# A change to a kernel

A Trainium2 kernel in raw Bass. Each change is traced through the code before it is run; then its result is given, and at the end why.

## The inputs

From the reference program:

~~~python
kernel_name = 'mk_seq_preln_d1_jaxref_r8_9956cf'
_drawn_inputs = setup_inputs
def setup_inputs(seed: int=0):
    np.random.seed(seed)
    _w = jnp.asarray
    def _L0_attn_setup():
        import jax, jax.numpy as jnp
        import numpy as np
        NUM_HEADS = 16
        EPS = 1e-06
        def _split_heads(t, h):
            b, s, d = t.shape
            return t.reshape(b, s, h, d // h).transpose(0, 2, 1, 3)
        key = jax.random.key(seed)
        ks = jax.random.split(key, 6)
        b, s, d = (4, 512, 128)
        scale = 1.0 / np.sqrt(d)
        return {'x': jax.random.normal(ks[0], (b, s, d), dtype=jnp.float32), 'wq': jax.random.normal(ks[1], (d, d), dtype=jnp.float32) * scale, 'wk': jax.random.normal(ks[2], (d, d), dtype=jnp.float32) * scale, 'wv': jax.random.normal(ks[3], (d, d), dtype=jnp.float32) * scale, 'wo': jax.random.normal(ks[4], (d, d), dtype=jnp.float32) * scale, 'bo': jnp.zeros((d,), dtype=jnp.float32)}
    _L0_attn_in = _L0_attn_setup()
    def _L0_ffn_setup():
        import jax, jax.numpy as jnp
        import numpy as np
        D_MODEL = 128
        N_EXPERTS = 16
        TOP_K = 2
        EXPERT_DIM = 128
        SHARED_DIM = 256
        B, T = (2, 128)
        key = jax.random.key(seed)
        ks = jax.random.split(key, 7)
        std = 0.02
        return {'x': jax.random.normal(ks[0], (B, T, D_MODEL), dtype=jnp.float32), 'router_w': jax.random.normal(ks[1], (N_EXPERTS, D_MODEL), dtype=jnp.float32) * std, 'gate_up_w': jax.random.normal(ks[2], (N_EXPERTS, D_MODEL, 2 * EXPERT_DIM), dtype=jnp.float32) * std, 'down_w': jax.random.normal(ks[3], (N_EXPERTS, EXPERT_DIM, D_MODEL), dtype=jnp.float32) * std, 'shared_gate_w': jax.random.normal(ks[4], (SHARED_DIM, D_MODEL), dtype=jnp.float32) * std, 'shared_up_w': jax.random.normal(ks[5], (SHARED_DIM, D_MODEL), dtype=jnp.float32) * std, 'shared_down_w': jax.random.normal(ks[6], (D_MODEL, SHARED_DIM), dtype=jnp.float32) * std}
    _L0_ffn_in = _L0_ffn_setup()
    _d = {'L0_attn_x': _L0_attn_in['x'], 'L0_attn_wq': _L0_attn_in['wq'], 'L0_attn_wk': _L0_attn_in['wk'], 'L0_attn_wv': _L0_attn_in['wv'], 'L0_attn_wo': _L0_attn_in['wo'], 'L0_attn_bo': _L0_attn_in['bo'], 'L0_ffn_router_w': _L0_ffn_in['router_w'], 'L0_ffn_gate_up_w': _L0_ffn_in['gate_up_w'], 'L0_ffn_down_w': _L0_ffn_in['down_w'], 'L0_ffn_shared_gate_w': _L0_ffn_in['shared_gate_w'], 'L0_ffn_shared_up_w': _L0_ffn_in['shared_up_w'], 'L0_ffn_shared_down_w': _L0_ffn_in['shared_down_w']}
    _x0 = _d['L0_attn_x']
    _d['L0_attn_x'] = jax.random.normal(jax.random.fold_in(jax.random.key(seed), 1), (16, 256, 128), dtype=_x0.dtype)
    del _x0
    return _d
def setup_inputs(seed=0):
    import zlib
    import numpy as np
    out = dict(_drawn_inputs(seed))
    spreads = {'L0_attn_bo': (0.0, 0.1)}
    factors = {'L0_attn_wq': 3.425,
     'L0_ffn_router_w': 8.0,
     'L0_ffn_gate_up_w': 8.0,
     'L0_ffn_down_w': 8.0,
     'L0_ffn_shared_gate_w': 6.899,
     'L0_ffn_shared_up_w': 6.837,
     'L0_ffn_shared_down_w': 6.81}
    for name, (base, spread) in spreads.items():
        noise = np.random.default_rng([zlib.crc32(name.encode()), seed]).standard_normal(out[name].shape)
        drawn = base * np.exp(spread * noise) if base else spread * noise
        out[name] = jnp.asarray(drawn.astype(out[name].dtype))
    for name, factor in factors.items():
        out[name] = (out[name] * factor).astype(out[name].dtype)
    return out
~~~

## The kernel

This version passes the check below. Parts that the changes do not touch are left out, as marked.

~~~python
import concourse.bass as bass
from concourse import mybir
from contextlib import ExitStack
P = 128
D = 128
HEADS = 16
HD = D // HEADS
BATCHES, SEQ = 16, 256
TOKENS = BATCHES * SEQ
EXPERTS, TOP_K = 16, 2
EXP_DIM = 128
SHARED = 256
LN_EPS, ATT_EPS = 1e-5, 1e-6
QUAD = 4
QTOK = QUAD * P
NQ = TOKENS // QTOK
# ... lines 17 to 44 stand in the diff
F_SG = EXPERTS * F_EXP
F_SU = F_SG + SHARED
# ... lines 47 to 53 stand in the diff
    x_v = x.rearrange("(q b p j) c -> q p b (j c)", b=SPQ, p=P, j=2)
    out_v = out.rearrange("(q b p j) c -> q p b (j c)", b=SPQ, p=P, j=2)
    with ExitStack() as ctx:
        def sb(name, shape, dt=F32):
            return ctx.enter_context(nc.sbuf_tensor(name, shape, dt))
        def pb(name, shape):
            return ctx.enter_context(nc.psum_tensor(name, shape, F32))
        def sem(name):
            return ctx.enter_context(nc.semaphore(name))
        routed = nc.dram_tensor("routed", ((EXPERTS + 1) * REGION, ROW), F32, kind="Internal").ap()
        results = nc.dram_tensor("results", (PAIRS, D), F32, kind="Internal").ap()
        res_v = results.rearrange("(q b p j k) c -> q p b (j k c)", b=SPQ, p=P, j=2, k=TOP_K)
        X = sb("X", [P, NQ * QTOK])
        X1 = sb("X1", [P, NQ * QTOK])
        ZT = sb("ZT", [P, NQ * QTOK])
        WA = sb("WA", [P, W_ALL])
        WF = sb("WF", [P, F_ALL])
        CN = sb("CN", [P, C_ALL])
# ... lines 72 to 75 left out
        ones = sb("ones", [P, P], BF16)
        tri = sb("tri", [P, P], BF16)
        eps = sb("eps", [P, 1])
        ident = CN[:, C_IDENT:C_IDENT + P]
# ... lines 80 to 82 left out
        ZB = sb("ZB", [P, NQ * QUAD * TOP_K * ROW])
        Z = ZB[:, :].rearrange("p (q t k r) -> p q t k r", q=NQ, t=QUAD, k=TOP_K)
# ... lines 85 to 88 left out
        rq = sb("rq", [P, QTOK])
        eq = sb("eq", [P, QTOK])
# ... lines 91 to 104 left out
        top_i = sb("top_i", [P, QUAD, 8], U32)
# ... lines 106 to 108 left out
        chosen_all = sb("chosen_all", [P, EXPERTS], BF16)
        slot = sb("slot", [P, QUAD, EXPERTS])
        slot_k = sb("slot_k", [P, QUAD, TOP_K, EXPERTS])
# ... lines 112 to 135 stand in the diff
        pKV = pb("pKV", [P, 2, 256])
        pN = pb("pN", [P, QUAD, 256])
        pZ = pb("pZ", [P, 512])
        pO = pN[:, 0:2, :].rearrange("p a c -> p (a c)")
# ... lines 140 to 146 stand in the diff
        pSU = [pN[:, 0:2, :].rearrange("p a c -> p (a c)"), pN[:, 2:4, :].rearrange("p a c -> p (a c)")]
        pSD = pAT[:, 0:2 * D]
# ... lines 149 to 155 stand in the diff
        c_ln, c_y, c_n1, c_n2 = sem("c_ln"), sem("c_y"), sem("c_n1"), sem("c_n2")
        a_T, a_xT, a_q, a_kv = sem("a_T"), sem("a_xT"), sem("a_q"), sem("a_kv")
        a_rk, a_ek, a_rq, a_eq, a_v = sem("a_rk"), sem("a_ek"), sem("a_rq"), sem("a_eq"), sem("a_v")
        a_kf, a_qf = sem("a_kf"), sem("a_qf")
        b_kv, b_mask, b_num = sem("b_kv"), sem("b_mask"), sem("b_num")
        b_den, b_rden, b_att = sem("b_den"), sem("b_rden"), sem("b_att")
        b_T, b_aT, b_wo = sem("b_T"), sem("b_aT"), sem("b_wo")
        c_x1, c_stats, c_aggr, c_rstd = sem("c_x1"), sem("c_stats"), sem("c_aggr"), sem("c_rstd")
        c_z, c_zdup, c_T, c_zT = sem("c_z"), sem("c_zdup"), sem("c_T"), sem("c_zT")
        c_lg, c_top, c_idx = sem("c_lg"), sem("c_top"), sem("c_idx")
        c_oh, c_ch, c_rank, c_chq, c_cha = sem("c_oh"), sem("c_ch"), sem("c_rank"), sem("c_chq"), sem("c_cha")
# ... lines 167 to 179 stand in the diff
        def wait(eng, semaphore, count):
            if not isinstance(count, int) or count > 0:
                eng.wait_ge(semaphore, count)
        def quad(t, q):
            return t[:, bass.ds(q * QTOK, QTOK)]
# ... lines 185 to 187 left out
            return q if q < 2 else q // 2 + 1
        def wait_apart(eng, semaphore, count):
            eng.wait_ge(semaphore, count)
# ... lines 191 to 204 stand in the diff
            for q in range(NQ):
                sp.dma_start(quad(X, q).rearrange("p (b f) -> p b f", b=SPQ), x_v[q]).then_inc(s_x[q], 16)
# ... lines 207 to 234 stand in the diff
        def _(pool):
            for q in range(NQ):
                pool.wait_ge(c_rows, q + 1)
                pool.wait_ge(c_pay, q + 1)
                wait_apart(pool, c_zdup, q + 1)
                for t in range(QUAD):
                    for k in range(TOP_K):
# ... lines 242 to 257 stand in the diff
            act.dma_start(WA[:, :], w_att).then_inc(s_wa, 16)
            act.dma_start(TOK[:, :], tokid).then_inc(s_tok, 16)
            def rstd(mv, rs, aggr, ln, y, q, tiles=range(QUAD)):
# ... lines 261 to 264 left out
                nc.scalar.activation(rs[:, 1, t], rs[:, 0, t], ACT.Exp, scale=-0.5).then_inc(y, 1)
            act.preload_act_table_set("natural_log_exp_and_others")
            def norm1(q):
                act.wait_ge(a_shift, unit_of(q) + 1)
                wait(act, a_T, q - 1)
                for t in range(QUAD):
                    i = nc.scalar.activation(XN[:, q % 2, t, :], X[:, bass.ds(q * QTOK + t * D, D)], ACT.Identity,
                                             bias=a_rs[:, 5, bass.ds(q * QUAD + t, 1)],
                                             scale=a_rs[:, 4, bass.ds(q * QUAD + t, 1)])
                i.then_inc(a_norm, 1)
            def tokens_t(q):
                act.wait_ge(a_T, q + 1)
                wait(act, a_q, q - 1)
                nc.scalar.copy(XNT[:, q % 2, :], pT[:, :]).then_inc(a_xT, 1)
            def step(s):
                this, att_, last, coming = has(s, 0), has(s, 1), has(s, 2), has(s, -1)
# ... lines 281 to 284 left out
                if this:
                    act.wait_ge(a_kv, s + 1)
                    nc.scalar.activation(rk[:, :, :], pKVN[:, :, 0:D], ACT.Relu, scale=-1.0).then_inc(a_rk, 1)
                    wait(act, b_kv, s - 1)
                    nc.scalar.copy(V[:, s % 2, :, 0:D], pKVN[:, :, D:2 * D]).then_inc(a_v, 1)
                    act.wait_ge(a_rk, s + 1)
                    wait(act, a_kf, s)
                    nc.scalar.activation(ek[:, :, :], rk[:, :, :], ACT.Exp, scale=-1.0).then_inc(a_ek, 1)
                    act.wait_ge(a_q, s + 1)
                    nc.scalar.activation(rq[:, :], pQ[:, :], ACT.Relu, scale=-1.0).then_inc(a_rq, 1)
                if last:
                    act.wait_ge(c_T, s - 1)
                    nc.scalar.copy(quad(ZT, s - 2), pZ[:, :]).then_inc(c_zT, 1)
                if this:
                    act.wait_ge(a_rq, s + 1)
                    wait(act, a_qf, s)
                    nc.scalar.activation(eq[:, :], rq[:, :], ACT.Exp, scale=-1.0).then_inc(a_eq, 1)
# ... lines 302 to 306 left out
                if att_:
                    q = s - 1
                    act.wait_ge(b_T, q + 1)
                    wait(act, b_wo, q)
                    nc.scalar.copy(attT[:, :], pAT).then_inc(b_aT, 1)
                if last:
                    q = s - 2
# ... lines 314 to 319 stand in the diff
                    tokens_t(s + 1)
            rstd(a_mv, a_rs, a_aggr, a_ln, a_y, 0, unit(0))
            norm1(0)
# ... lines 323 to 360 stand in the diff
                act.wait_ge(c_out, q + 1)
                act.dma_start(out_v[q], quad(X1, q).rearrange("p (b f) -> p b f", b=SPQ)).then_inc(s_out, 16)
            act.wait_ge(s_out, 16 * NQ)
        @block.vector
# ... lines 365 to 376 stand in the diff
                i.then_inc(stats, 1)
            def bn_aggr(stat, mv, stats, aggr, q, tiles=range(QUAD)):
# ... lines 379 to 382 left out
            def newton1(mv, rs, y, n1, q, tiles=range(QUAD)):
                t = slice(tiles.start, tiles.stop)
                dve.wait_ge(y, q + 1)
                nc.vector.scalar_tensor_tensor(rs[:, 2, t], mv[:, t, 1], LN_EPS, rs[:, 1, t], ALU.add, ALU.mult).then_inc(n1, 1)
            def newton2(rs, n1, n2, q, tiles=range(QUAD)):
                t = slice(tiles.start, tiles.stop)
                dve.wait_ge(n1, q + 1)
                nc.vector.scalar_tensor_tensor(rs[:, 3, t], rs[:, 2, t], -0.5, rs[:, 1, t], ALU.mult, ALU.mult).then_inc(n2, 1)
            def newton3(rs, n2, rstd, q, tiles=range(QUAD)):
                t = slice(tiles.start, tiles.stop)
                dve.wait_ge(n2, q + 1)
                nc.vector.scalar_tensor_tensor(rs[:, 4, t], rs[:, 3, t], 1.5, rs[:, 1, t], ALU.add, ALU.mult).then_inc(rstd, 1)
            def shift1(u):
                t = slice(unit(u).start, unit(u).stop)
                dve.wait_ge(a_rstd, u + 1)
                nc.vector.scalar_tensor_tensor(a_rs[:, 5, t], a_mv[:, t, 0], -1.0, a_rs[:, 4, t], ALU.mult, ALU.mult).then_inc(a_shift, 1)
            def residual(q):
                dve.wait_ge(b_wo, q + 1)
                nc.vector.tensor_tensor(quad(X1, q), pO, quad(X, q), ALU.add).then_inc(c_x1, 1)
# ... lines 402 to 407 left out
            def mask(q):
                dve.wait_ge(b_kv, q + 1)
                wait(dve, b_num, q)
# ... lines 411 to 413 left out
                nc.vector.tensor_tensor(
                    KV[:, :, D:RK], pKV[:, :, D:D + 1].to_broadcast([P, SPQ, HEADS]),
                    CN[:, C_MASK + D:C_MASK + RK].unsqueeze(1).to_broadcast([P, SPQ, HEADS]),
                    ALU.mult).then_inc(b_mask, 1)
            def attend1(q):
                dve.wait_ge(b_num, q + 1)
                nc.vector.tensor_scalar(den[:, :, :], pN[:, :, D:RK], ATT_EPS, None, ALU.add).then_inc(b_den, 1)
                dve.wait_ge(b_den, q + 1)
                nc.vector.reciprocal(rden[:, :, :], den[:, :, :]).then_inc(b_rden, 1)
            def attend2(q):
                dve.wait_ge(b_rden, q + 1)
                wait(dve, b_T, q)
                nc.vector.tensor_tensor(
                    att[:, :, :].rearrange("p t (h d) -> p t h d", d=HD),
                    pN[:, :, 0:D].rearrange("p t (h d) -> p t h d", d=HD),
                    rden[:, :, :].unsqueeze(3).to_broadcast([P, QUAD, HEADS, HD]), ALU.mult).then_inc(b_att, 1)
            def features_q(q, par):
                dve.wait_ge(a_eq, q + 1)
                wait(dve, b_num, q - 1)
                nc.vector.scalar_tensor_tensor(QF[:, par, :], pQ[:, :], 1.0, eq[:, :], ALU.add, ALU.max).then_inc(a_qf, 1)
# ... lines 434 to 490 left out
            def step(s):
                this, att_, last, tail = has(s, 0), has(s, 1), has(s, 2), has(s, 3)
# ... lines 493 to 527 left out
            def bias_parts():
                dve.wait_ge(s_bo, 16)
                with nc.allow_low_precision("three bfloat16 parts that add up to the float32 number"):
                    nc.vector.tensor_copy(bo_part[0][:, :], bo_row[:, :]).then_inc(s_parts, 1)
                    dve.wait_ge(s_parts, 1)
                    nc.vector.tensor_tensor(bo_rest[:, 0, :], bo_row[:, :], bo_part[0][:, :], ALU.subtract).then_inc(s_parts, 1)
                    dve.wait_ge(s_parts, 2)
                    nc.vector.tensor_copy(bo_part[1][:, :], bo_rest[:, 0, :]).then_inc(s_parts, 1)
                    dve.wait_ge(s_parts, 3)
                    nc.vector.tensor_tensor(bo_rest[:, 1, :], bo_rest[:, 0, :], bo_part[1][:, :], ALU.subtract).then_inc(s_parts, 1)
                    dve.wait_ge(s_parts, 4)
                    nc.vector.tensor_copy(bo_part[2][:, :], bo_rest[:, 1, :]).then_inc(s_parts, 1)
            statistics(0)
            dve.wait_ge(s_cn, 16)
            nc.vector.tensor_copy(tri[:, :], CN[:, C_TRI:C_TRI + P]).then_inc(s_tri, 1)
            newton(0)
            bias_parts()
# ... lines 545 to 564 stand in the diff
                nc.vector.tensor_tensor(sh_h[:, :], pSU[pair], sh_s[:, :], ALU.mult).then_inc(h_h, 1)
            def shared_add(i):
                dve.wait_ge(h_d, i + 1)
# ... lines 568 to 608 stand in the diff
                        shared_h(it + (AHEAD - 1))
                    if j == 9:
# ... lines 611 to 624 stand in the diff
                x1 = quad(X1, q).rearrange("p (t c) -> p t c", t=QUAD)
                nc.vector.tensor_tensor(x1, x1, y_of[:, q, :, 0, :], ALU.add).then_inc(c_sum, 1)
                dve.wait_ge(c_sum, q + 1)
                nc.vector.tensor_tensor(x1, x1, y_of[:, q, :, 1, :], ALU.add).then_inc(c_out, 1)
            def due(k):
                return min(NQ, max(0, 2 * k - 5))
# ... lines 631 to 638 left out
            for q in range(due(HALVES - 1 - AFTER), NQ):
                total(q)
        @block.tensor
        def _(pe):
# ... lines 643 to 646 left out
            pe.wait_ge(s_ones, 1)
# ... lines 648 to 650 left out
            def shared_gu_part(i, part, pair=0):
                f, w0, bank = part // 2, (F_SG, F_SU)[part % 2], (pSG, pSU)[part % 2][pair]
                if part == 0:
                    wait(pe, h_h, i - 1 if isinstance(i, int) else i)
# ... lines 655 to 658 left out
            def shared_d_part(i, t):
                if t == 0:
                    pe.wait_ge(h_h, i + 1)
                    wait(pe, h_add, i)
# ... lines 663 to 674 left out
            def tokens_t(q):
                pe.wait_ge(a_norm, q + 1)
                wait(pe, a_xT, q)
# ... lines 678 to 715 left out
            def logits(q):
                pe.wait_ge(c_zT, q + 1)
                for t in range(QUAD):
                    at = q * QTOK + t * P
# ... lines 720 to 736 left out
            def ranks(q):
                pe.wait_ge(s_tri, 1)
                pe.wait_ge(c_ch, q + 1)
                wait(pe, c_cha, q)
# ... lines 741 to 747 left out
            def step(s):
                this, att_, last, coming = has(s, 0), has(s, 1), has(s, 2), has(s, -1)
                filling, draining = s < 2, s >= NQ
# ... lines 751 to 765 left out
                if s == NQ + 1:
                    pe.wait_ge(c_x1, NQ)
# ... lines 768 to 776 left out
                if att_:
                    if filling:
                        hold(pZ, 3)
                    att_t(s - 1)
                if last:
                    if draining:
                        hold(pT, 3)
# ... lines 784 to 786 left out
                if last:
                    if draining:
                        hold(pT, 6)
                    ranks(s - 2)
            step(-1)
            for s in range(NQ + 2):
                step(s)
# ... lines 794 to 815 stand in the diff
                        shared_gu_part(it + (AHEAD - 1), j - 1)
                    if 7 <= j <= 8:
# ... lines 818 to 842 stand in the diff
                    shared_gu(i + 2)
            pe.wait_ge(t_table, 2)
# ... lines 845 to 859 stand in the diff
            for i in range(AFTER, HALVES):
                shared_d(i)
                if i + 2 < HALVES:
                    shared_gu(i + 2)
def kernel(L0_attn_x, L0_attn_wq, L0_attn_wk, L0_attn_wv, L0_attn_wo, L0_attn_bo, L0_ffn_router_w,
           L0_ffn_gate_up_w, L0_ffn_down_w, L0_ffn_shared_gate_w, L0_ffn_shared_up_w, L0_ffn_shared_down_w):
    import numpy as np
    import concourse.bacc as bacc
    from concourse.bass_utils import run_bass_kernel_spmd
    f32 = np.float32
    t = lambda a: np.asarray(a).T
    w_att = np.ascontiguousarray(np.concatenate(
        [t(L0_attn_wq), t(L0_attn_wk), t(L0_attn_wv), t(L0_attn_wo), t(L0_ffn_router_w)], axis=1))
    experts = np.concatenate([np.asarray(L0_ffn_gate_up_w), np.asarray(L0_ffn_down_w)], axis=2)
    experts = experts.transpose(1, 0, 2).reshape(P, -1)
    s_down = t(L0_ffn_shared_down_w).reshape(SHARED // P, P, D).transpose(1, 0, 2).reshape(P, -1)
    w_ffn = np.ascontiguousarray(np.concatenate(
        [experts, t(L0_ffn_shared_gate_w), t(L0_ffn_shared_up_w), s_down], axis=1))
    i, c = np.arange(P)[:, None], np.arange(P)[None, :]
    e = np.arange(EXPERTS)[None, :]
    consts = np.zeros((P, C_ALL), f32)
    consts[:, C_IDENT:C_IDENT + P] = i == c
    consts[:, C_TRI:C_TRI + P] = i < c
# ... lines 883 to 892 stand in the diff
        "x": np.ascontiguousarray(np.asarray(L0_attn_x).reshape(TOKENS, D)),
        "w_att": w_att,
        "bo": np.ascontiguousarray(np.asarray(L0_attn_bo).reshape(1, D)),
        "w_ffn": w_ffn,
        "consts": consts,
        "tokid": tokid.astype(np.uint32),
# ... lines 899 to 904 left out
    return r.results[0]["out"].reshape(BATCHES, SEQ, D)
~~~

## The check

Each version is built for the chip and then run in the instruction-level simulator with its race detector on. The run must end, and the outputs must be finite and agree with the reference within bounds. A version can fail by a data race, a semaphore race, a deadlock, NaN or inf, wrong values, a read of memory that it has not written, or a refusal by the build. The simulator fills memory that was never written with NaN and refuses most reads of bytes that still belong to an earlier tile.

## Change 1, to the kernel above

~~~diff
--- before.py
+++ after.py
@@ -17,28 +17,31 @@
 SPQ = QTOK // SEQ
 RK = D + HEADS
 REGION = TOKENS + P
-REGION_BLOCKS = REGION // P
 ROW = D + 2
-SKIP = 1 << 20
 PAIRS = TOP_K * TOKENS
-MAX_BLOCKS = PAIRS // P + EXPERTS - 1
+BLOCKS = PAIRS // P
+MAX_ITEMS = BLOCKS + EXPERTS - 1
 BODY = 16
-TURNS = -(-MAX_BLOCKS // BODY)
-BLOCKS = TURNS * BODY
+TURNS = -(-MAX_ITEMS // BODY)
+ITEMS = TURNS * BODY
 HALF = 2 * P
 HALVES = TOKENS // HALF
-AHEAD = 7
+AHEAD = 5
 AFTER = AHEAD + TURNS - 1
-ACT_PADS = 6
-LEAD = 4
+LEAD = 5
 PARTS = 3
-PAD_PARTS = 16
+PAD_ROWS = 8
+YROW = D + 2
+T_ROW, T_EXP, T_Y = 0, 1, 2
 C_IDENT, C_TRI, C_MASK = 0, P, 2 * P
 C_IOTA = C_MASK + RK
 C_BASE = C_IOTA + EXPERTS
 C_SLOT = C_BASE + EXPERTS
 C_CUM = C_SLOT + 1
-C_ALL = C_CUM + 2 * EXPERTS
+C_STRICT = C_CUM + EXPERTS
+C_ONE = C_STRICT + EXPERTS
+C_BLOCK = C_ONE + EXPERTS
+C_ALL = C_BLOCK + BLOCKS
 W_Q, W_KV, W_O, W_R = 0, D, 3 * D, 4 * D
 W_ALL = 4 * D + EXPERTS
 F_EXP = 2 * EXP_DIM + D
@@ -47,7 +50,7 @@
 F_SD = F_SU + SHARED
 F_ALL = F_SD + SHARED // P * D
 def preln_block(nc, x, w_att, bo, w_ffn, consts, tokid, out):
-    assert BODY % 2 == 0 and AHEAD % 2 == 1 and P == D == EXP_DIM
+    assert BODY % 2 == 0 and AHEAD % 2 == 1 and P == D == EXP_DIM and BLOCKS % PAD_ROWS == 0
     F32, BF16 = mybir.dt.float32, mybir.dt.bfloat16
     U32, I32 = mybir.dt.uint32, mybir.dt.int32
     ALU, ACT, AX = mybir.AluOpType, mybir.ActivationFunctionType, mybir.AxisListType
@@ -112,24 +115,28 @@
         ROWS = sb("ROWS", [P, NQ, QUAD, TOP_K], U32)
         gate_e = sb("gate_e", [P, QUAD, TOP_K])
         gate_1 = sb("gate_1", [P, QUAD, TOP_K])
-        pad = sb("pad", [PAD_PARTS, P // PAD_PARTS, ROW])
+        pad = sb("pad", [P, PAD_ROWS, ROW])
         pad_at = sb("pad_at", [1, EXPERTS], I32)
-        nb_a = sb("nb_a", [EXPERTS, P], I32)
-        nb_b = sb("nb_b", [EXPERTS, P], I32)
-        nb = sb("nb", [EXPERTS, P])
+        cnt_e = sb("cnt_e", [EXPERTS, P])
+        ends_a = sb("ends_a", [EXPERTS, 2, P], I32)
+        ends_b = sb("ends_b", [EXPERTS, 2, P], I32)
+        top_b = sb("top_b", [EXPERTS, P])
+        split = sb("split", [EXPERTS, P])
         before = sb("before", [P, EXPERTS])
-        before_nb = sb("before_nb", [P, EXPERTS])
-        blk = sb("blk", [P, 3])
-        table_f = sb("table_f", [P, 2])
-        table_b = sb("table_b", [1, LEAD + P], I32)
-        table_e = sb("table_e", [1, LEAD + P], I32)
+        before_v = sb("before_v", [P, 2, EXPERTS])
+        item = sb("item", [P, 3])
+        item_b = sb("item_b", [P, 1])
+        item_r = sb("item_r", [P, 2])
+        within = sb("within", [P, BLOCKS], BF16)
+        table_f = sb("table_f", [P, 3])
+        table = sb("table", [1, 3, LEAD + P], I32)
+        done = sb("done", [1, BLOCKS], I32)
         XS = sb("XS", [P, BODY, ROW])
-        Y = sb("Y", [P, BODY, D])
+        Y = sb("Y", [P, (BLOCKS + 1) * YROW])
         xhT = sb("xhT", [P, 2, 2, P])
         sg = sb("sg", [P, 2, EXP_DIM])
         h = sb("h", [P, 2, EXP_DIM])
-        sh_s = sb("sh_s", [P, 2 * HALF])
-        sh_h = sb("sh_h", [P, 2 * HALF])
+        sh_s, sh_h = rq, eq
         pT = pb("pT", [P, 512])
         pQ = pb("pQ", [P, 512])
         pKVN = pb("pKVN", [P, QUAD, 256])
@@ -140,7 +147,7 @@
         pAT = pKV[:, :, :].rearrange("p a c -> p (a c)")
         pL = pZ[:, 0:QUAD * EXPERTS].rearrange("p (t e) -> p t e", e=EXPERTS)
         pR = pZ[:, 128:128 + QUAD * EXPERTS].rearrange("p (t e) -> p t e", e=EXPERTS)
-        pXH = pT[:, 0:2 * P].rearrange("p (a c) -> p a c", a=2)
+        pXH = [pT[:, 0:2 * P].rearrange("p (a c) -> p a c", a=2), pN[:, 2, :].rearrange("p (a c) -> p a c", a=2)]
         pGU = [pQ, pZ]
         pY = pKVN[:, 0, 0:D]
         pSG = [pKVN[:, 2:4, :].rearrange("p a c -> p (a c)"), pQ]
@@ -149,7 +156,7 @@
         s_cn, s_tok, s_wa, s_wf = sem("s_cn"), sem("s_tok"), sem("s_wa"), sem("s_wf")
         waited = sem("waited")
         s_x = [sem(f"s_x{q}") for q in range(NQ)]
-        s_ones, s_pad, s_tri, s_bo, s_parts = sem("s_ones"), sem("s_pad"), sem("s_tri"), sem("s_bo"), sem("s_parts")
+        s_ones, s_tri, s_bo, s_parts = sem("s_ones"), sem("s_tri"), sem("s_bo"), sem("s_parts")
         a_stats, a_aggr, a_rstd, a_norm = sem("a_stats"), sem("a_aggr"), sem("a_rstd"), sem("a_norm")
         a_ln, a_y, a_n1, a_n2 = sem("a_ln"), sem("a_y"), sem("a_n1"), sem("a_n2")
         a_shift = sem("a_shift")
@@ -167,13 +174,14 @@
         c_slot, c_slotk, c_rows = sem("c_slot"), sem("c_slotk"), sem("c_rows")
         c_ge, c_g1, c_pay = sem("c_ge"), sem("c_g1"), sem("c_pay")
         scat = [sem("scat0"), sem("scat1")]
-        t_cnt, t_nba, t_nbb, t_nb, t_cum = sem("t_cnt"), sem("t_nba"), sem("t_nbb"), sem("t_nb"), sem("t_cum")
-        t_v, t_tab, t_row, t_table, t_pad, t_pads = (sem("t_v"), sem("t_tab"), sem("t_row"),
-                                                     sem("t_table"), sem("t_pad"), sem("t_pads"))
+        t_cnt, t_cnts, t_end, t_int, t_shift, t_split = (sem("t_cnt"), sem("t_cnts"), sem("t_end"), sem("t_int"),
+                                                         sem("t_shift"), sem("t_split"))
+        t_cum, t_v, t_tab, t_row, t_table = sem("t_cum"), sem("t_v"), sem("t_tab"), sem("t_row"), sem("t_table")
+        t_pad, t_still, t_pads, t_zero = sem("t_pad"), sem("t_still"), sem("t_pads"), sem("t_zero")
         xs = [sem(f"xs{j}") for j in range(BODY)]
-        ysc = [sem(f"ysc{j}") for j in range(BODY // 2)]
+        ysc = [sem(f"ysc{j}") for j in range(4)]
         s_T, s_xhT, s_gu, s_silu, s_h = sem("s_T"), sem("s_xhT"), sem("s_gu"), sem("s_silu"), sem("s_h")
-        s_D, s_y = sem("s_D"), sem("s_y")
+        s_D, s_acc = sem("s_D"), sem("s_acc")
         h_gu, h_silu, h_h, h_d, h_add = sem("h_gu"), sem("h_silu"), sem("h_h"), sem("h_d"), sem("h_add")
         yl = [sem(f"yl{q}") for q in range(NQ)]
         c_sum, c_out, s_out = sem("c_sum"), sem("c_out"), sem("s_out")
@@ -191,14 +199,10 @@
             eng.sem_inc(waited, 1)
         def has(s, lag):
             return 0 <= s - lag < NQ
-        def values(eng, row, start, count, most):
+        def values(eng, row, most):
             return nc.values_load_multi_w_load_instructions(
-                row[0:1, bass.ds(start, count)], engines=(eng.engine,), min_val=0, max_val=most,
+                row, engines=(eng.engine,), min_val=0, max_val=most,
                 skip_runtime_bounds_check_because="the table is clamped where it is made")[1]
-        def pads(eng, first, count):
-            for at in values(eng, pad_at, first, count, EXPERTS * REGION - P):
-                eng.dma_start(routed[bass.ds(at, P), :].rearrange("(p r) c -> p r c", p=PAD_PARTS),
-                              pad[:, :, :]).then_inc(t_pads, 16)
         block = ctx.enter_context(nc.Block())
         @block.sync
         def _(sp):
@@ -207,28 +211,35 @@
                 if q == 0:
                     sp.dma_start(bo_row[:, :], bo).then_inc(s_bo, 16)
             sp.dma_start(WF[:, :], w_ffn).then_inc(s_wf, 16)
-            sp.wait_ge(s_pad, 1)
-            sp.dma_start(routed[EXPERTS * REGION:EXPERTS * REGION + P, :].rearrange("(p r) c -> p r c", p=PAD_PARTS),
-                         pad[:, :, :]).then_inc(t_pads, 16)
+            sp.wait_ge(t_pad, 1)
+            for g in range(EXPERTS + 1):
+                sp.dma_start(routed[g * REGION:g * REGION + P, :].rearrange("(p r) c -> p r c", r=PAD_ROWS),
+                             pad[0:P // PAD_ROWS, :, :]).then_inc(t_still, 16)
+            sp.dma_start(Y[:, 0:BLOCKS * YROW].rearrange("p (a f) -> p a f", f=PAD_ROWS * ROW),
+                         pad[:, :, :].rearrange("p r c -> p (r c)").unsqueeze(1)
+                         .to_broadcast([P, BLOCKS // PAD_ROWS, PAD_ROWS * ROW])).then_inc(t_zero, 16)
+            sp.dma_start(Y[:, BLOCKS * YROW:], pad[:, 0, :]).then_inc(t_zero, 16)
+            sp.wait_ge(t_still, 16 * (EXPERTS + 1))
             sp.wait_ge(t_pad, 2)
-            pads(sp, 0, EXPERTS - ACT_PADS)
-            def places(it):
-                return values(sp, table_b, it * BODY + LEAD, BODY, EXPERTS * REGION_BLOCKS)
-            def load(it, at):
+            for at in values(sp, pad_at[0:1, :], EXPERTS * REGION):
+                sp.dma_start(routed[bass.ds(at, P), :], pad[:, 0, :]).then_inc(t_pads, 16)
+            def rows(it):
+                return values(sp, table[0:1, T_ROW, bass.ds(it * BODY + LEAD, BODY)], EXPERTS * REGION)
+            def load(it, at, first):
                 for j in range(BODY):
-                    if j % 2 == 0:
-                        wait(sp, ysc[j // 2], it * 32)
-                    sp.dma_start(XS[:, j, :], routed[bass.ds(at[j] * P, P), :]).then_inc(xs[j], 16)
+                    if j % 2 == 0 and not first:
+                        sp.wait_ge(s_acc, it * BODY + (j + 2 - BODY))
+                    sp.dma_start(XS[:, j, :], routed[bass.ds(at[j], P), :]).then_inc(xs[j], 16)
             sp.wait_ge(t_table, 2)
-            at = places(0)
-            sp.wait_ge(t_pads, 16 * (EXPERTS + 1))
+            at = rows(0)
+            sp.wait_ge(t_pads, 16 * EXPERTS)
             for s_ in scat:
                 sp.wait_ge(s_, 16 * QUAD * TOP_K * NQ // 2)
-            load(0, at)
+            load(0, at, True)
             with sp.Fori(1, TURNS) as it:
-                load(it, places(it))
+                load(it, rows(it), False)
             for s_ in ysc:
-                sp.wait_ge(s_, 32 * TURNS)
+                sp.wait_ge(s_, 16 * BLOCKS // 4)
             for q in range(NQ):
                 sp.dma_start(YL[:, q, :].rearrange("p (b f) -> p b f", b=SPQ), res_v[q]).then_inc(yl[q], 16)
         @block.gpsimd
@@ -242,16 +253,16 @@
                         nc.gpsimd.indirect_dma_start(
                             routed, bass.IndirectOffsetOnAxis(ap=ROWS[:, q, t, k:k + 1], axis=0),
                             Z[:, q, t, k, :], None).then_inc(scat[q % 2], 16)
-            def scatter(it, apart):
-                for j in range(BODY):
-                    if j % apart == 0:
-                        wait_apart(pool, s_y, it * BODY + (j + apart))
-                    nc.gpsimd.indirect_dma_start(
-                        results, bass.IndirectOffsetOnAxis(ap=XS[:, j, D:D + 1].bitcast(U32), axis=0),
-                        Y[:, j, :], None, bounds_check=PAIRS - 1, oob_is_err=False).then_inc(ysc[j // 2], 16)
-            scatter(0, 1)
-            with pool.Fori(1, TURNS) as it:
-                scatter(it, 2)
+            last = [b for b in range(BLOCKS) if b < 4 or (b < 16 and b % 2 == 1) or b % 4 == 3]
+            pool.wait_ge(t_table, 2)
+            need = [pool.value_load(done[0:1, b:b + 1], min_val=1, max_val=ITEMS) for b in last]
+            for b in range(BLOCKS):
+                if b == 0 or b - 1 in last:
+                    at = next(i for i in range(len(last)) if last[i] >= b)
+                    wait_apart(pool, s_acc, need[at])
+                nc.gpsimd.indirect_dma_start(
+                    results, bass.IndirectOffsetOnAxis(ap=Y[:, b * YROW + D:b * YROW + D + 1].bitcast(U32), axis=0),
+                    Y[:, b * YROW:b * YROW + D], None).then_inc(ysc[b % 4], 16)
         @block.scalar
         def _(act):
             act.dma_start(CN[:, :], consts).then_inc(s_cn, 16)
@@ -314,6 +325,8 @@
                     act.wait_ge(c_top, q + 1)
                     wait(act, c_g1, q)
                     nc.scalar.activation(gate_e[:, :, :], top[:, :, 0:TOP_K], ACT.Exp, scale=-1.0).then_inc(c_ge, 1)
+                    if q == NQ - 1:
+                        act.preload_act_table_set("silu_and_others")
                     act.wait_ge(c_z, q + 1)
                     nc.scalar.copy(Z[:, q, :, 1, 0:D], Z[:, q, :, 0, 0:D]).then_inc(c_zdup, 1)
                 if coming:
@@ -323,38 +336,37 @@
             rstd(a_mv, a_rs, a_aggr, a_ln, a_y, 1, unit(1))
             for s in range(-1, NQ + 2):
                 step(s)
+            def item_t(n, j, rows=True, hid=True):
+                a, b = (0 if rows else 1), (2 if hid else 1)
+                act.wait_ge(s_T, n + 1)
+                wait(act, s_D, n - 4)
+                wait(act, s_gu, n - 1)
+                nc.scalar.copy(xhT[:, j % 2, a:b, :], pXH[j % 2][:, a:b, :]).then_inc(s_xhT, 1)
             def silu(n, j):
                 act.wait_ge(s_gu, n + 1)
                 wait(act, s_h, n - 1)
                 nc.scalar.activation(sg[:, j % 2, :], pGU[j % 2][:, 0:EXP_DIM], ACT.Silu).then_inc(s_silu, 1)
-            def scaled(n, j):
-                act.wait_ge(s_D, n + 1)
-                nc.scalar.activation(Y[:, j, :], pY, ACT.Copy, scale=XS[:, j, D + 1:D + 2]).then_inc(s_y, 1)
             def shared(i, pair=0):
                 act.wait_ge(h_gu, i + 1)
                 wait(act, h_h, i)
                 nc.scalar.activation(sh_s[:, :], pSG[pair][:, :], ACT.Silu).then_inc(h_silu, 1)
-            shared(0)
-            act.wait_ge(t_pad, 2)
-            for i in range(1, AHEAD):
-                if i <= ACT_PADS // 2:
-                    pads(act, EXPERTS - ACT_PADS + 2 * (i - 1), 2)
+            for i in range(AHEAD):
                 shared(i, i % 2)
             def body(it, first):
                 for j in range(BODY):
                     n = it * BODY + j
                     if not first and j == 5:
                         shared(it + (AHEAD - 1))
+                    item_t(n, j, hid=not (first and j < 3))
                     if not (first and j < 1):
                         silu(n - 1, (j - 1) % BODY)
-                    if not (first and j < 4):
-                        scaled(n - 4, (j - 4) % BODY)
             body(0, True)
             with act.Fori(1, TURNS) as it:
                 body(it, False)
-            silu(BLOCKS - 1, BODY - 1)
-            for k in range(4, 0, -1):
-                scaled(BLOCKS - k, BODY - k)
+            for k in range(3):
+                item_t(ITEMS + k, k, rows=False)
+                if k == 0:
+                    silu(ITEMS - 1, BODY - 1)
             for i in range(AFTER, HALVES):
                 shared(i, i % 2)
             for q in range(NQ):
@@ -365,12 +377,10 @@
         def _(dve):
             nc.vector.memset(ones[:, :], 1.0)
             nc.vector.memset(chosen_all[:, :], 0.0)
-            nc.vector.memset(table_e[0:1, 0:LEAD], 0).then_inc(t_table, 1)
+            nc.vector.memset(table[0:1, :, 0:LEAD], 0).then_inc(t_table, 1)
             nc.vector.memset(eps[:, :], LN_EPS)
             nc.vector.memset(pad[:, :, :], 0.0).then_inc(t_pad, 1)
             nc.vector.memset(V[:, :, :, D:D + 1], 1.0).then_inc(s_ones, 1)
-            dve.wait_ge(t_pad, 1)
-            nc.vector.memset(pad[:, :, D:D + 1].bitcast(U32), SKIP).then_inc(s_pad, 1)
             def bn_stats(src, at, stat, stats, tiles=range(QUAD)):
                 for t in tiles:
                     i = nc.vector.bn_stats(stat[:, t, :], src[:, bass.ds(at + t * D, D)])
@@ -545,20 +555,24 @@
             statistics(1)
             newton(1)
             dve.wait_ge(s_tok, 16)
-            nc.vector.tensor_copy(Z[:, :, :, :, D].bitcast(U32),
+            nc.vector.tensor_copy(Z[:, :, :, :, D],
                                   TOK[:, :].rearrange("p (q t k) -> p q t k", q=NQ, t=QUAD))
             statistics(2)
             for s in range(NQ + 3):
                 step(s)
-            def transposed(n, j, rows=True, hid=True):
-                a, b = (0 if rows else 1), (2 if hid else 1)
-                dve.wait_ge(s_T, n + 1)
-                wait(dve, s_D, n - 4)
-                nc.vector.tensor_copy(xhT[:, j % 2, a:b, :], pXH[:, a:b, :]).then_inc(s_xhT, 1)
             def hidden(n, j):
                 dve.wait_ge(s_silu, n + 1)
+                wait(dve, s_T, n + 2)
                 nc.vector.tensor_tensor(h[:, j % 2, :], pGU[j % 2][:, EXP_DIM:2 * EXP_DIM], sg[:, j % 2, :],
                                         ALU.mult).then_inc(s_h, 1)
+            def gather(n, j, y):
+                wait(dve, s_acc, n)
+                index = Y[:, D:].bitcast(U32)[:, bass.ds(y, 1)]
+                nc.vector.tensor_tensor(index, XS[:, j, D:D + 1], index, ALU.add)
+                dve.wait_ge(s_D, n + 1)
+                part = Y[:, bass.ds(y, D)]
+                nc.vector.scalar_tensor_tensor(part, pY, XS[:, j, D + 1:D + 2], part,
+                                               ALU.mult, ALU.add).then_inc(s_acc, 1)
             def shared_h(i, pair=0):
                 dve.wait_ge(h_silu, i + 1)
                 wait(dve, h_d, i)
@@ -568,41 +582,51 @@
                 x1 = X1[:, bass.ds(i * HALF, HALF)]
                 nc.vector.tensor_tensor(x1, pSD, x1, ALU.add).then_inc(h_add, 1)
             dve.wait_ge(t_cnt, 1)
-            cnt = pZ[0:EXPERTS, 0:P]
-            nc.vector.tensor_scalar(nb_a[:, :], cnt, float(P - 1), None, ALU.add).then_inc(t_nba, 1)
             nc.vector.tensor_tensor(pad_at[0:1, :], pZ[0:1, 256:256 + EXPERTS], CN[0:1, C_BASE:C_BASE + EXPERTS],
                                     ALU.add).then_inc(t_pad, 1)
-            dve.wait_ge(t_nba, 1)
-            nc.vector.tensor_single_scalar(nb_b[:, :], nb_a[:, :], 7, ALU.arith_shift_right).then_inc(t_nbb, 1)
-            dve.wait_ge(t_nbb, 1)
-            nc.vector.tensor_copy(nb[:, :], nb_b[:, :]).then_inc(t_nb, 1)
+            nc.vector.tensor_copy(cnt_e[:, :], pZ[0:EXPERTS, 0:P]).then_inc(t_cnts, 1)
+            dve.wait_ge(t_end, 1)
+            end = pZ[0:EXPERTS, P:2 * P]
+            nc.vector.tensor_scalar(ends_a[:, 0, :], end, float(P - 1), None, ALU.add)
+            nc.vector.tensor_copy(ends_a[:, 1, :], end).then_inc(t_int, 1)
+            dve.wait_ge(t_int, 1)
+            nc.vector.tensor_single_scalar(ends_b[:, :, :], ends_a[:, :, :], 7, ALU.arith_shift_right).then_inc(t_shift, 1)
+            dve.wait_ge(t_shift, 1)
+            nc.vector.tensor_copy(top_b[:, :], ends_b[:, 0, :])
+            nc.vector.tensor_tensor(split[:, :], ends_b[:, 0, :], ends_b[:, 1, :], ALU.subtract).then_inc(t_split, 1)
             shared_h(0)
             dve.wait_ge(t_cum, 1)
-            cum = pZ[:, 0:EXPERTS]
-            nbs = pZ[:, EXPERTS:2 * EXPERTS]
             slot_id = CN[:, C_SLOT:C_SLOT + 1]
-            nc.vector.tensor_scalar(before[:, :], cum, slot_id, None, ALU.is_le).then_inc(t_v, 1)
+            nc.vector.tensor_scalar(before[:, :], pZ[:, 0:EXPERTS], slot_id, None, ALU.is_le).then_inc(t_v, 1)
             dve.wait_ge(t_v, 1)
-            nc.vector.tensor_tensor(before_nb[:, :], before[:, :], nbs, ALU.mult).then_inc(t_v, 1)
-            nc.vector.tensor_reduce(blk[:, 0:1], before[:, :], AX.X, ALU.add).then_inc(t_v, 1)
+            nc.vector.tensor_tensor(before_v[:, :, :], before[:, :].unsqueeze(1).to_broadcast([P, 2, EXPERTS]),
+                                    pZ[:, EXPERTS:3 * EXPERTS].rearrange("p (a e) -> p a e", a=2), ALU.mult).then_inc(t_v, 1)
+            nc.vector.tensor_reduce(item[:, 0:1], before[:, :], AX.X, ALU.add).then_inc(t_v, 1)
             dve.wait_ge(t_v, 3)
-            nc.vector.tensor_reduce(blk[:, 1:2], before_nb[:, :], AX.X, ALU.add).then_inc(t_v, 1)
-            nc.vector.tensor_scalar(blk[:, 2:3], blk[:, 0:1], float(REGION_BLOCKS), slot_id, ALU.mult, ALU.add).then_inc(t_v, 1)
-            nc.vector.tensor_scalar(table_f[:, 1:2], blk[:, 0:1], float(EXPERTS - 1), float(F_EXP), ALU.min, ALU.mult)
-            dve.wait_ge(t_v, 5)
-            nc.vector.tensor_scalar(table_f[:, 0:1], blk[:, 2:3], blk[:, 1:2], float(EXPERTS * REGION_BLOCKS),
-                                    ALU.subtract, ALU.min).then_inc(t_tab, 1)
+            nc.vector.tensor_reduce(item[:, 1:3], before_v[:, :, :], AX.X, ALU.add).then_inc(t_v, 1)
+            nc.vector.tensor_scalar(table_f[:, T_EXP:T_EXP + 1], item[:, 0:1], float(EXPERTS - 1), float(F_EXP), ALU.min, ALU.mult)
+            dve.wait_ge(t_v, 4)
+            nc.vector.tensor_scalar(item_b[:, :], item[:, 1:2], -1.0, slot_id, ALU.mult, ALU.add).then_inc(t_v, 1)
+            nc.vector.tensor_scalar(item_r[:, 0:1], item[:, 0:1], float(REGION), item[:, 2:3], ALU.mult, ALU.subtract).then_inc(t_v, 1)
+            dve.wait_ge(t_v, 6)
+            nc.vector.scalar_tensor_tensor(item_r[:, 1:2], item_b[:, :], float(P), item_r[:, 0:1], ALU.mult, ALU.add).then_inc(t_v, 1)
+            nc.vector.tensor_scalar(table_f[:, T_Y:T_Y + 1], item_b[:, :], float(BLOCKS), float(YROW), ALU.min, ALU.mult)
+            nc.vector.tensor_scalar(within[:, :], CN[:, C_BLOCK:C_BLOCK + BLOCKS], item_b[:, :], None, ALU.is_ge)
+            dve.wait_ge(t_v, 7)
+            nc.vector.tensor_scalar(table_f[:, T_ROW:T_ROW + 1], item_r[:, 1:2], float(P), float(EXPERTS * REGION),
+                                    ALU.add, ALU.min).then_inc(t_tab, 1)
             shared_h(1, 1)
             shared_add(0)
             dve.wait_ge(t_row, 1)
-            nc.vector.tensor_copy(table_b[0:1, LEAD:], pZ[0:1, P:2 * P])
-            nc.vector.tensor_copy(table_e[0:1, LEAD:], pZ[0:1, 2 * P:3 * P]).then_inc(t_table, 1)
+            nc.vector.tensor_copy(done[0:1, :], pZ[0:1, 64:64 + BLOCKS])
+            nc.vector.tensor_copy(table[0:1, :, LEAD:], pZ[0:1, P:4 * P].rearrange("p (a c) -> p a c", a=3)).then_inc(t_table, 1)
             for i in range(1, AHEAD):
                 if i + 1 < AHEAD:
                     shared_h(i + 1, (i + 1) % 2)
-                if i + 1 < AHEAD:
                     shared_add(i)
+            dve.wait_ge(t_zero, 32)
             def body(it, first):
+                y = values(dve, table[0:1, T_Y, bass.ds(it * BODY, BODY)], BLOCKS * YROW)
                 for j in range(BODY):
                     n = it * BODY + j
                     if not first and j == 6:
@@ -611,14 +635,16 @@
                         shared_add(it + (AHEAD - 1))
                     if not (first and j < 2):
                         hidden(n - 2, (j - 2) % BODY)
-                    transposed(n, j, hid=not (first and j < 3))
+                    if not (first and j < LEAD):
+                        gather(n - LEAD, (j - LEAD) % BODY, y[j])
             body(0, True)
             with dve.Fori(1, TURNS) as it:
                 body(it, False)
-            for k in range(3):
+            y = values(dve, table[0:1, T_Y, ITEMS:ITEMS + LEAD], BLOCKS * YROW)
+            for k in range(LEAD):
                 if k < 2:
-                    hidden(BLOCKS - 2 + k, BODY - 2 + k)
-                transposed(BLOCKS + k, k, rows=False)
+                    hidden(ITEMS - 2 + k, BODY - 2 + k)
+                gather(ITEMS - LEAD + k, BODY - LEAD + k, y[k])
             def total(q):
                 dve.wait_ge(yl[q], 16)
                 dve.wait_ge(h_add, 2 * q + 2)
@@ -794,22 +820,27 @@
             def transposes(n, it, j, rows=True, hid=True):
                 if rows:
                     pe.wait_ge(xs[j], it * 16 + 16)
-                wait(pe, s_xhT, n)
+                wait(pe, s_xhT, n - 1)
                 if rows:
-                    i = nc.tensor.transpose(pXH[:, 0, :], XS[:, j, 0:D], ident)
+                    i = nc.tensor.transpose(pXH[j % 2][:, 0, :], XS[:, j, 0:D], ident)
                 if hid:
                     pe.wait_ge(s_h, n - 2)
-                    i = nc.tensor.transpose(pXH[:, 1, :], h[:, (j - 3) % 2, :], ident)
+                    i = nc.tensor.transpose(pXH[j % 2][:, 1, :], h[:, (j - 3) % 2, :], ident)
                 i.then_inc(s_T, 1)
             def gate_up(n, j, w):
+                pe.wait_ge(s_xhT, n + 1)
+                wait(pe, s_h, n - 1)
                 nc.tensor.matmul(pGU[j % 2][:, 0:2 * EXP_DIM], xhT[:, j % 2, 0, :],
                                  WF[:, bass.ds(w, 2 * EXP_DIM)], start=True, stop=True).then_inc(s_gu, 1)
             def down(n, j, w):
-                wait(pe, s_y, n)
+                pe.wait_ge(s_xhT, n + 4)
+                wait(pe, s_acc, n)
                 nc.tensor.matmul(pY, xhT[:, (j + 3) % 2, 1, :], WF[:, 2 * EXP_DIM:][:, bass.ds(w, D)],
                                  start=True, stop=True).then_inc(s_D, 1)
+            def experts(it, start, count):
+                return values(pe, table[0:1, T_EXP, bass.ds(it * BODY + start, count)], (EXPERTS - 1) * F_EXP)
             def body(it, first):
-                w = values(pe, table_e, it * BODY, BODY + LEAD, (EXPERTS - 1) * F_EXP)
+                w = experts(it, 1, BODY + 3)
                 for j in range(BODY):
                     n = it * BODY + j
                     if not first and 1 <= j <= 4:
@@ -818,25 +849,31 @@
                         shared_d_part(it + (AHEAD - 1), j - 7)
                     transposes(n, it, j, hid=not (first and j < 3))
                     if not (first and j < 1):
-                        gate_up(n - 1, (j - 1) % BODY, w[j - 1 + LEAD])
+                        gate_up(n - 1, (j - 1) % BODY, w[j + 3])
                     if not (first and j < 4):
-                        down(n - 4, (j - 4) % BODY, w[j - 4 + LEAD])
+                        down(n - 4, (j - 4) % BODY, w[j])
             pe.wait_ge(c_cha, NQ)
             pe.wait_ge(c_slot, NQ)
             nc.tensor.matmul(pZ[0:EXPERTS, 0:P], chosen_all[:, :], ones[:, :], start=True, stop=True)
             nc.tensor.matmul(pZ[0:1, 256:256 + EXPERTS], ones[:, 0:1], chosen_all[:, :], start=True, stop=True).then_inc(t_cnt, 1)
+            pe.wait_ge(t_cnts, 1)
+            nc.tensor.matmul(pZ[0:EXPERTS, P:2 * P], CN[0:EXPERTS, C_CUM:C_CUM + EXPERTS], cnt_e[:, :],
+                             start=True, stop=True).then_inc(t_end, 1)
             pe.wait_ge(c_zT, NQ)
             shared_gu(1)
-            pe.wait_ge(t_nb, 1)
+            pe.wait_ge(t_split, 1)
             pe.wait_ge(t_pad, 2)
-            nc.tensor.matmul(pZ[:, 0:2 * EXPERTS], nb[:, :], CN[0:EXPERTS, C_CUM:C_CUM + 2 * EXPERTS],
+            nc.tensor.matmul(pZ[:, 0:2 * EXPERTS], split[:, :], CN[0:EXPERTS, C_STRICT:C_STRICT + 2 * EXPERTS],
+                             start=True, stop=False)
+            nc.tensor.matmul(pZ[:, 0:EXPERTS], top_b[:, :], CN[0:EXPERTS, C_ONE:C_ONE + EXPERTS], start=False, stop=True)
+            nc.tensor.matmul(pZ[:, 2 * EXPERTS:3 * EXPERTS], cnt_e[:, :], CN[0:EXPERTS, C_ONE:C_ONE + EXPERTS],
                              start=True, stop=True).then_inc(t_cum, 1)
             shared_d(0)
             shared_gu(2)
             pe.wait_ge(t_tab, 1)
-            for a in range(2):
-                i = nc.tensor.matmul(pZ[0:1, 128 + a * P:128 + (a + 1) * P], table_f[:, a:a + 1], ident, start=True, stop=True)
-            i.then_inc(t_row, 1)
+            for a in (T_ROW, T_EXP, T_Y):
+                nc.tensor.matmul(pZ[0:1, (a + 1) * P:(a + 2) * P], table_f[:, a:a + 1], ident, start=True, stop=True)
+            nc.tensor.matmul(pZ[0:1, 64:64 + BLOCKS], ones[:, 0:1], within[:, :], start=True, stop=True).then_inc(t_row, 1)
             for i in range(1, AHEAD - 1):
                 shared_d(i)
                 if i + 2 < AHEAD:
@@ -845,15 +882,13 @@
             body(0, True)
             with pe.Fori(1, TURNS) as it:
                 body(it, False)
-            w = values(pe, table_e, BLOCKS, LEAD, (EXPERTS - 1) * F_EXP)
+            w = experts(TURNS, 1, 4)
             for k in range(4):
                 if k < 3:
-                    transposes(BLOCKS + k, 0, k, rows=False)
-                else:
-                    pe.wait_ge(s_xhT, BLOCKS + k)
+                    transposes(ITEMS + k, 0, k, rows=False)
                 if k == 0:
-                    gate_up(BLOCKS - 1, BODY - 1, w[LEAD - 1])
-                down(BLOCKS - 4 + k, BODY - 4 + k, w[LEAD - 4 + k])
+                    gate_up(ITEMS - 1, BODY - 1, w[3])
+                down(ITEMS - 4 + k, BODY - 4 + k, w[k])
             pe.wait_ge(h_h, AFTER)
             shared_gu(AFTER)
             shared_gu(AFTER + 1)
@@ -883,10 +918,12 @@
     consts[:, C_MASK:C_MASK + D] = i // HD == c // HD
     consts[:, C_MASK + D:C_MASK + RK] = i // HD == e
     consts[:, C_IOTA:C_IOTA + EXPERTS] = e
-    consts[:, C_BASE:C_BASE + EXPERTS] = e * REGION
+    consts[:, C_BASE:C_BASE + EXPERTS] = P + e * REGION
     consts[:, C_SLOT:C_SLOT + 1] = i
     consts[0:EXPERTS, C_CUM:C_CUM + EXPERTS] = i[:EXPERTS] <= e
-    consts[0:EXPERTS, C_CUM + EXPERTS:C_ALL] = i[:EXPERTS] == e
+    consts[0:EXPERTS, C_STRICT:C_STRICT + EXPERTS] = i[:EXPERTS] < e
+    consts[0:EXPERTS, C_ONE:C_ONE + EXPERTS] = i[:EXPERTS] == e
+    consts[:, C_BLOCK:C_BLOCK + BLOCKS] = np.arange(BLOCKS)[None, :]
     q, b, j, k = np.meshgrid(np.arange(NQ), np.arange(SPQ), np.arange(2), np.arange(TOP_K), indexing="ij")
     tokid = ((q * QTOK + b * SEQ + j) * TOP_K + k).reshape(1, -1) + 2 * TOP_K * i
     arrays = {
~~~

### Trace

1. Hunks in order.
 - Constants: BLOCKS = 8192/128 = 64, MAX_ITEMS = 79, TURNS = 5, ITEMS = 80, AHEAD = 5, AFTER = 9, LEAD = 5, YROW = 130; CN columns are re-laid.
 - Buffers: new table arithmetic tiles; `Y` becomes [P, 65*130]; `sh_s, sh_h = rq, eq`; `pXH` becomes two buffers, pT and pN[:, 2, :].
 - Semaphores: s_pad and s_y go; t_still, t_zero, s_acc and others come.
 - SP: 17 front pads, Y zeroing, 16 dynamic back pads, row-addressed loads.
 - Pool: 64 scatters gated by `done`.
 - ACT: copies transposes (`item_t`); `scaled` goes.
 - DVE: `gather` accumulates into Y; table maths is new.
 - PE: waits and table matmuls. Host: constants.

2. Table arithmetic. The `C_CUM` matmul gives the inclusive end of each expert. `ends_b` holds ceil and floor of end/128; `split` is their difference. Items through e number top_e + sum of split below e, which the STRICT matmul (`stop=False`) plus the `C_ONE` matmul on cols 0:16 produce. The second has `start=False` on bits the first set, so it adds. The third, `start=True` at cols 32:48, clears bits only after the sum is complete. The total is at most 64+15 = 79.

3. Block of item s is s minus the earlier splits. Example: ends 100 and 300 give splits 1, 1 and cumulative 1, 3+1 = 4. Item 0 is block 0 of expert 0; items 1..3 are blocks 0..2 of expert 1. Past the last item, split_15 = 0 since 8192 is aligned, so item_b ≥ 64 and clamps to the spare block. `within` is false for those, so `done[b]` counts exactly the items up to block b, 1..79, inside the stated 1..80.

4. Row = e*REGION + 128 + b*128 - start. Can it read unwritten DRAM? The lowest offset is 1, covered by the front pad. The highest is 128+cnt+127, covered by the back pad at `P + e*REGION + cnt`. An empty expert at an unaligned end reads only those pads. Dummy items clamp to 16*REGION, zeroed by g=16. With cnt = 4096 the back pad enters the next front pad, after `wait_ge(t_still, 272)`; it stays below the next expert's data. The largest pad_at is 15*4224+128+4096 = 67584 = EXPERTS*REGION, within the bound.

5. Y: eight groups of 1040 floats fill 8320 columns, then 130 more; both increments give `t_zero` 32, awaited before the first gather. The index view reaches 8320+128 = 8448 in 8450. Each Y row of the 64 real blocks receives one real id and zeros otherwise; ids now travel as floats (`Z[..., D]` without bitcast) and add into a zero U32 below 2^24. Weights of padded rows are 0 and their pY is finite.

6. Gather's index add reads XS before `wait_ge(s_D, n + 1)`. Is the load ordered? At that position `hidden(n+3)` stands earlier on DVE and waits s_silu n+4, hence gate_up(n+3), issued after PE waited for xs of item n. In the tail, gather(75) follows hidden(78). Ordered. Repeated Y updates wait s_acc n. The index add has no increment, but the following DVE instruction has, and the Trainium skill's TensorE page calls the VectorE queue strict FIFO.

7. XS reuse: trip it, even j waits s_acc it*16+j-14. For it=1, j=0 that is 2, items 0 and 1 consumed. For it=4, j=14 it is 64, items through 63. Correct. PE's read of those items precedes their gather.

8. Pipeline buffers.
 - transposes(n) needs s_xhT n-1: item n-2 copied, the same pXH parity.
 - item_t(n) needs s_D n-4 and s_gu n-1: both xhT halves free.
 - gate_up(n) needs s_h n-1: pGU free.
 - hidden(n) needs s_T n+2: h of n-2 read by transposes(n+1).
 - down(n) needs s_xhT n+4 and s_acc n: input ready, pY free.

9. Cycle check at PE position m. transposes(m) needs hidden(m-3), DVE position m-1, whose predecessors need down(m-7). down(m-4) needs gather(m-5) at DVE position m, behind hidden(m-2), which needs gate_up(m-2) and transposes(m-1), both from PE position m-1. No cycle. Tail: hidden(79) needs s_T 81, met by transposes(80); down(79) needs s_xhT 83, met by item_t(82).

10. Table indices. PE slice starts at it*16+1 with a lead of 5, so w[k] is item it*16+k-4; gate_up(n-1) uses w[j+3], down(n-4) w[j]. The DVE slice starts at it*16, so y[j] is item n-5. Tail PE reads 81..84 for items 76..79; DVE reads 80..84 for 75..79. Correct.

11. DVE reads `table` into registers without waiting t_table. What orders its own copy? shared_h(2) follows the copy and raises h_h to 3; PE's shared_d(2) awaits that and raises h_d to 3, which shared_add(2) awaits before the register loads. Closed indirectly.

12. pXH[1] shares a bank with pSU[1]. Loop halves use pair 0. Before body(0), shared_d(3) waits h_h 4, so the last pair 1 reads are done. Afterwards shared_gu(9) follows down(79), which waited for all ACT copies. pQ is free through s_h 79. The half sequence: gu 0..4 first, d(4) at j=7,8 of the first body, 5..8 in the loop, 9..15 after; none is missed. Whether `due` paces well lies partly in omitted lines; its totals (at most 3 at k=4, 7 at k=6) stay behind the adds.

13. sh_s and sh_h are [P, 512], as needed. The printed rq readers are ACT; eq readers are DVE, which writes sh_h. No printed line uses them later.

14. pZ in the table phase: PE waits t_cnts, t_split and t_tab, each after the last DVE read; rows take cols 128..511 and `done` 64..127; t_table 2 precedes gate_up into pZ.

15. Pool: 22 thresholds, 0..3, odd 5..15, then 19..63 by fours. Each block uses the first threshold at or beyond it; item_b is monotone, so Y is final. Each ysc gets 16 scatters, 256 = 16*64//4. Every pair id is covered once.

16. Operands: each DVE op has at most one PSUM tensor; matmul pairs match in dtype. Mixed F32/U32 in the index add converts through fp32. Y grows SBUF by 25608 bytes while 4096 are dropped; YL's definition and others are left out, so the total cannot be formed.

17. Weighing: no printed line yields a race, cycle or wrong value. The riskiest new access is the DVE register load of `table`, closed by h_h, shared_d(2) and h_d; residual risks are space, register counts and the mixed-dtype add. The forecast is a pass.

Verdict before the run: it passes the check (chance of passing: 79 in 100).

### Result

The version deadlocked.

~~~text
DeadlockException: Deadlock detected!
simulate(): machine quiescent with 6 timeline(s) still parked — deadlock:
  The program has branches, so an instruction said to be still to come may never run.
  Core 0: ACT is stuck at I-1730 (TensorCopy, kernel.py:344): s_gu (Sem211) is 80 and must be >= 81. Everything found on this core that adds to it has run; PE I-4741 (Matmult, kernel.py:833) is the last in program order.
  Core 0: PE is stuck at I-4776 (EventSemaphore, just before kernel.py:838): s_xhT (Sem210) is 82 and must be >= 83. ACT I-1730 (TensorCopy, kernel.py:344) would add 1, but ACT is stuck at it.
  Core 0: PL is stuck at I-4876 (EventSemaphore, just after kernel.py:263): barrier_Pool_Activation_PE_DVE_SP_gather (Sem96) is 1 and must be >= 4. PE I-4869 (Drain, just after kernel.py:690) would add 1, but comes 68 instructions after I-4776, where PE is stuck; 2 more instructions would add to it.
  Core 0: DVE is stuck at I-5015 (FusedRegOps, just before kernel.py:574): s_D (Sem214) is 79 and must be >= 80. PE I-4783 (Matmult, kernel.py:838) would add 1, but comes 2 instructions after I-4776, where PE is stuck.
  Core 0: SP is stuck at I-4874 (EventSemaphore, just after kernel.py:244): barrier_Pool_Activation_PE_DVE_SP_release (Sem97) is 0 and must be >= 1. PL I-4877 (EventSemaphore) would add 4, but comes 1 instruction after I-4876, where PL is stuck.
~~~

## Trying a fix

ACT waits at line 344 for `s_gu` 81, but all 80 adds have run. In the tail, `item_t(ITEMS + k, k, rows=False)` has n = 80, 81, 82, so `wait(act, s_gu, n - 1)`, which change 1 added, asks for 79, 80, 81; `gate_up` runs only for items 0..79. PE's `down(79)` thus finds `s_xhT` at 82, not 83, and DVE's `gather(79)` finds `s_D` at 79, not 80. Pool and SP stand at the closing barrier; the sixth timeline is not printed. That wait protects only the row half of `xhT`, which the tail does not write; the hidden half has `s_D` n-4. So it belongs under `rows`. The other tail waits, up to `s_T` 83, `s_h` 80 and `s_acc` 79, have producers.

~~~diff
--- before.py
+++ after.py
@@ -341,5 +341,6 @@
                 act.wait_ge(s_T, n + 1)
                 wait(act, s_D, n - 4)
-                wait(act, s_gu, n - 1)
+                if rows:
+                    wait(act, s_gu, n - 1)
                 nc.scalar.copy(xhT[:, j % 2, a:b, :], pXH[j % 2][:, a:b, :]).then_inc(s_xhT, 1)
             def silu(n, j):
~~~

`item_t(82)` now needs only `s_T` 83 and `s_D` 78, from `transposes(82)` and `down(77)`, both ahead of the stuck PE wait. It raises `s_xhT` to 83, which frees `down(79)` and `gather(79)`. Body calls keep their wait, and the tail copies write only the half guarded by `s_D`, so no race is added. The late shared halves, final sums and numerical comparison remain unproved; a hidden fault there is the main risk. Chance of passing: 88 in 100.

The patched version passed the check.

The run confirms that the drain now ends and that the check finds no second fault behind it; the patched version was not run on a chip. The patch cures the fault: body calls keep their `s_gu` wait, and the tail drops a wait that its copies do not need. It gives up no part of the change. No other printed wait exceeds its semaphore's total.

## Why change 1 failed

The rule is arithmetic in the code: a threshold above the total of all increments is never met. The Trainium skill's page on debugging hangs names unsatisfiable semaphore waits as a cause of hangs, so a chip would hang too (not run).

Before the change, the copies stood on DVE in `transposed`, which waited for `s_T` and `s_D` alone. Its three drain calls had no wait on `s_gu` that could outrun the items.

The trace in hindsight. Step 9 went wrong, and step 8 stopped short: what it says of the buffers is true. It wrote "item_t(n) needs s_D n-4 and s_gu n-1" and closed on the buffers being free. It never put the last n into the second wait.

Step 9 checked the tail but closed with "down(79) needs s_xhT 83, met by item_t(82)". That assumed `item_t(82)` could start. The consumer's threshold was compared with its producer, but the producer's own waits were not.

The printed lines were enough to see it. Step 9's cycle argument covers steady PE positions, where `gate_up` keeps advancing, and says nothing about n beyond 80. Step 17 found no "race, cycle or wrong value" in the printed lines and left out a wait above its semaphore's total, so its forecast of a pass was wrong.

A small slip in step 4: the highest row an item reads is offset cnt + 254, since b*128 - start is at most cnt - 1. The back pad still covers it.

To carry over. When a pipelined helper is called past the last item to drain the pipeline, put the largest n into every wait inside it and compare each threshold with that semaphore's total increments. A wait for a half that the drain call skips (`rows=False`) may have no producer left.
